# A change to a kernel

A Trainium2 kernel in raw Bass. Each change is traced through the code before it is run; then its result is given, and at the end why.

## The inputs

From the reference program:

~~~python
kernel_name = 'mk_xattn_ffn_d2_seqx_r4_8ca3ec'
~~~

The reference program's inputs, by name, type and shape:

~~~text
x: float32 [64, 128, 256]
ctx_1024: float32 [64, 128, 256]
L0_xattn_Wq: float32 [256, 256]
L0_xattn_bq: float32 [256]
L0_xattn_Wk: float32 [256, 256]
L0_xattn_bk: float32 [256]
L0_xattn_Wv: float32 [256, 256]
L0_xattn_bv: float32 [256]
L0_xattn_Wo: float32 [256, 256]
L0_xattn_bo: float32 [256]
L0_ffn_ln1_w: float32 [256]
L0_ffn_ln1_b: float32 [256]
L0_ffn_ln2_w: float32 [256]
L0_ffn_ln2_b: float32 [256]
L0_ffn_smha_sim: float32 [256, 8]
L0_ffn_smha_gates: float32 [8]
L0_ffn_q_proj: float32 [8, 256, 128]
L0_ffn_k_proj: float32 [8, 256, 128]
L0_ffn_v_proj: float32 [8, 256, 128]
L0_ffn_o_proj: float32 [8, 128, 256]
L0_ffn_moe_sim: float32 [256, 8]
L0_ffn_moe_gates: float32 [8]
L0_ffn_w1: float32 [8, 256, 256]
L0_ffn_w2: float32 [8, 256, 256]
L1_xattn_Wq: float32 [256, 256]
L1_xattn_bq: float32 [256]
L1_xattn_Wk: float32 [256, 256]
L1_xattn_bk: float32 [256]
L1_xattn_Wv: float32 [256, 256]
L1_xattn_bv: float32 [256]
L1_xattn_Wo: float32 [256, 256]
L1_xattn_bo: float32 [256]
L1_ffn_router_w: float32 [8, 256]
L1_ffn_router_b: float32 [8]
L1_ffn_expert_w: float32 [8, 256, 256]
L1_ffn_expert_b: float32 [8, 256]
~~~

## The kernel

This version passes the check below. Parts that the changes do not touch are left out, as marked.

~~~python
from collections import namedtuple
from contextlib import ExitStack
import numpy as np
import concourse.bass as bass
from concourse import mybir
F32 = mybir.dt.float32
F32R = mybir.dt.float32r
BF16 = mybir.dt.bfloat16
ALU = mybir.AluOpType
ACT = mybir.ActivationFunctionType
AX = mybir.AxisListType
P = 128
C = 256
KT = C // P
H = 16
# ... lines 16 to 18 left out
UH = 4
UNITS = H // UH
LN_EPS = 1e-5
HIDDEN = 1e30
CHUNK = 8
LARGEST = 3e38
class Named:
    pass
def named(**values):
    return namedtuple("named", values)(*values.values())
def wait(eng, sem, value):
    if isinstance(value, int) and value <= 0:
        return
    eng.wait_ge(sem, value)
def is_(index, value):
    return isinstance(index, int) and index == value
def mm3(pe, out, left, right, first, last):
    pe.matmul(out, left[0], right[0], start=first, stop=False)
    pe.matmul(out, left[1], right[0], start=False, stop=False)
    return pe.matmul(out, left[0], right[1], start=False, stop=last)
def clear(nc, sems):
    with nc.Block() as block:
        @block.sync
        def _(sp):
            for sem in sems:
                sp.sem_clear(sem)
# ... lines 45 to 50 stand in the diff
            bits = np.array([rest], np.float32).view(np.uint32) & np.uint32(0xFFFF0000)
            out.append(np.float64(bits.view(np.float32)[0]))
            rest = rest - out[-1]
        return out
    count_q, count_k = np.zeros((P, P)), np.zeros((P, P))
    for j in range(UNITS):
        half, quarter = k % 2 == j // 2, k % 4 == j
        more = 1.5 if j % 2 == j // 2 else 2.0
        for r, (mine, times) in enumerate(((half, 2.0), (quarter, more))):
# ... lines 60 to 70 stand in the diff
        "euler": np.full((P, 2, E), np.e),
    }
ROWS = [(f"{L}_xattn_{n}", C) for L in ("L0", "L1") for n in ("bv", "bo")] + [
    (f"L0_ffn_{n}", C) for n in ("ln1_w", "ln1_b", "ln2_w", "ln2_b")] + [
    ("L0_ffn_smha_gates", E), ("L0_ffn_moe_gates", E), ("L1_ffn_router_b", E)]
COLUMNS = [(f"{L}_xattn_{n}", 1) for L in ("L0", "L1") for n in ("bq", "bk")] + [
    ("L0_ffn_smha_sim", E), ("L0_ffn_moe_sim", E), ("L1_ffn_router_w", E)]
def layouts(a):
    on_partitions = lambda w: w.reshape(KT, P, -1).transpose(1, 0, 2).reshape(P, -1)
    def score_order(w):
        return w.reshape(-1, UNITS, 2, 2, D).transpose(0, 2, 1, 3, 4).reshape(w.shape)
    def value_order(w):
        return w.reshape(-1, 2, 2, UH, D).transpose(0, 2, 1, 3, 4).reshape(w.shape)
    def output_order(w):
        return w.reshape(KT, 2, UH, D, C).transpose(0, 2, 1, 3, 4).reshape(C, C)
    def attention_weights(wq, wk, wv, wo):
        return np.concatenate([on_partitions(w) for w in (score_order(wq), score_order(wk), value_order(wv),
                                                          output_order(wo))], 1)
    a = dict(a)
    for L in ("L0", "L1"):
        for n in ("bq", "bk"):
            a[f"{L}_xattn_{n}"] = score_order(a[f"{L}_xattn_{n}"])
        a[f"{L}_xattn_bv"] = value_order(a[f"{L}_xattn_bv"])
    n_seq = a["ctx_1024"].shape[0]
    ctx = a["ctx_1024"].reshape(n_seq // 2, 2, P, KT, P).transpose(0, 4, 3, 1, 2).reshape(n_seq // 2, P, KT * 2 * P)
    L0, L1 = ([a[f"{L}_xattn_{n}"] for n in ("Wq", "Wk", "Wv", "Wo")] for L in ("L0", "L1"))
    qkv = np.concatenate([a[f"L0_ffn_{n}_proj"] for n in "qkv"], 2)
    columns = {**a, "L1_ffn_router_w": a["L1_ffn_router_w"].T}
    expert_b = np.zeros((P, C), a["L1_ffn_expert_b"].dtype)
    expert_b[:E] = a["L1_ffn_expert_b"]
    return {
        "x": a["x"], "ctx": ctx,
        "constants": np.concatenate([c.reshape(P, -1).astype(np.float32) for c in constants().values()], 1),
        "rows": np.concatenate([a[n] for n, _ in ROWS]),
        "columns": np.concatenate([on_partitions(columns[n]) for n, _ in COLUMNS], 1),
        "expert_b": expert_b,
        "weights0": attention_weights(*(w.T for w in L0)),
        "weights1": np.concatenate([on_partitions(w) for w in qkv] + [w for w in a["L0_ffn_o_proj"]], 1),
        "weights2": np.concatenate([on_partitions(w) for n in ("w1", "w2") for w in a[f"L0_ffn_{n}"]], 1),
        "weights3": attention_weights(*L1),
        "weights4": np.concatenate([on_partitions(w.T) for w in a["L1_ffn_expert_w"]], 1),
    }
def prepare(nc, S, name, pieces=(), norms=0):
    hi_done = S.sem(f"{name}_hi")
    lo_done = S.sem(f"{name}_lo")
    step = S.sem(f"{name}_step")
    root = S.sem(f"{name}_root")
# ... lines 118 to 128 left out
        def _(act):
            def rounds(some):
                for _, (hi, _, src) in some:
                    act.activation(hi, src, ACT.Copy).then_inc(hi_done, 1)
            rounds(parts[0])
            if norms >= 1:
                act.wait_ge(step, FIRST_VAR)
                act.activation(S.root[:], S.var[:], ACT.Sqrt).then_inc(root, 1)
            rounds(parts[1])
            if norms >= 2:
                act.wait_ge(step, SECOND_VAR)
                act.activation(S.root[:], S.var[:], ACT.Sqrt).then_inc(root, 1)
            rounds(parts[2])
        @block.vector
        def _(dve):
            done = [0]
            def then(ins):
                done[0] += 1
                ins.then_inc(step, 1)
                dve.wait_ge(step, done[0])
            diff, var = S.rstd2, S.var
            if norms >= 1:
                then(dve.tensor_tensor(S.mean[:], even[:, :, 1], odd[:, :, 1], ALU.add))
                then(dve.tensor_tensor(diff[:], even[:, :, 1], odd[:, :, 1], ALU.subtract))
                then(dve.tensor_scalar(S.mean[:], S.mean[:], 0.5, None, ALU.mult))
                then(dve.tensor_tensor(diff[:], diff[:], diff[:], ALU.mult))
                then(dve.tensor_tensor(var[:], even[:, :, 2], odd[:, :, 2], ALU.add))
                then(dve.tensor_scalar(diff[:], diff[:], 0.25, LN_EPS, ALU.mult, ALU.add))
                then(dve.scalar_tensor_tensor(var[:], var[:], 1.0 / C, diff[:], ALU.mult, ALU.add))
            rests(dve, parts[0], False)
            if norms >= 1:
                dve.wait_ge(root, 1)
                then(dve.reciprocal(S.rstd[:], S.root[:]))
            if norms >= 2:
                then(dve.tensor_scalar(var[:], var[:], LN_EPS, None, ALU.subtract))
                then(dve.tensor_tensor(var[:], var[:], S.rstd[:], ALU.mult))
                then(dve.tensor_tensor(var[:], var[:], S.rstd[:], ALU.mult))
                then(dve.tensor_scalar(var[:], var[:], LN_EPS, None, ALU.add))
            rests(dve, parts[1], False)
            if norms >= 2:
                dve.wait_ge(root, 2)
                then(dve.reciprocal(S.rstd2[:], S.root[:]))
                then(dve.tensor_tensor(S.rstd2[:], S.rstd2[:], S.rstd[:], ALU.mult))
            rests(dve, parts[2], False)
        @block.gpsimd
        def _(pool):
            for some in parts:
                rests(pool, some, True)
# ... lines 177 to 179 left out
def attention(nc, S, L, ctx_dram, W, bias, counted, load_next):
    NP = S.n_seq // 2
    UP = 2 * UNITS
    with ExitStack() as mem:
        def sb(name, shape, dt=F32):
            return mem.enter_context(nc.sbuf_tensor(f"{L}_{name}", shape, dt))
        own_sems = []
        def sem(name):
            own_sems.append(mem.enter_context(nc.semaphore(f"{L}_{name}")))
            return own_sems[-1]
# ... lines 190 to 196 left out
        v_pad = sb("v_pad", [P, 2, 2, 2, 2 * UH, 32])
        probs = sb("probs", [P, 2, UH, P])
        probsT = sb("probsT", [P, 2, UH, P])
        neg_max = sb("neg_max", [P, UNITS, UH])
        sums, recip = sb("sums", [P, 2, KT, UH, 2]), sb("recip", [P, 2, KT, UH * 2])
        recip_wide = sb("recip_wide", [P, 2, KT, UH * 2 * D])
        o_raw, o_sb = sb("o_raw", [P, 2, 2, KT * P]), sb("o", [P, KT * P])
        oT = [sb("oT_hi", [P, 2, KT, P], F32R), sb("oT_lo", [P, 2, KT, P], F32R)]
        score_bank = [S.bank[u].rearrange("p (h k) -> p h k", h=UH) for u in range(UNITS)]
        pT_ps = S.bank[4].rearrange("p (h k) -> p h k", h=UH)
# ... lines 207 to 210 left out
        ctx_loaded = [sem("ctx_even_loaded"), sem("ctx_odd_loaded")]
        n_ready, bo_added, x_done = sem("n_ready"), sem("bo_added"), sem("x_done")
        tn_ready, nhi_ready, nlo_ready = sem("tn_ready"), sem("nhi_ready"), sem("nlo_ready")
        chi_ready, clo_ready = sem("chi_ready"), sem("clo_ready")
        q_made, k_made, v_made, y_made = sem("q_made"), sem("k_made"), sem("v_made"), sem("y_made")
        q_ready, kT_ready, v_ready, v_cleared = sem("q_ready"), sem("kT_ready"), sem("v_ready"), sem("v_cleared")
        halves_ready = sem("halves_ready")
        scores_ready, max_ready, exp_done = sem("scores_ready"), sem("max_ready"), sem("exp_done")
        pT_made, pT_ready, pv_done, o_kept = sem("pT_made"), sem("pT_ready"), sem("pv_done"), sem("o_kept")
        recip_done, recip_spread, recip_turned = sem("recip_done"), sem("recip_spread"), sem("recip_turned")
        o_done, o_ready, stats_done = sem("o_done"), sem("o_ready"), sem("stats_done")
        more = lambda p, ahead: not any(is_(p, NP - 1 - d) for d in range(ahead))
# ... lines 223 to 231 left out
        with nc.Block() as block:
            @block.sync
            def _(sp):
                def load(p, b):
                    wait(sp, clo_ready, p - 1)
                    sp.dma_start(ctx_in[:, b], ctx_dram[bass.ds(p, 1)].rearrange("n p c -> (n p) c")
                                 ).then_inc(ctx_loaded[b], 16)
                load(0, 0)
                load(1, 1)
                next_loaded = load_next(sp)
                if NP > 4:
                    with sp.Fori(1, NP // 2 - 1) as i:
                        for b in range(2):
                            load(2 * i + b, b)
                for b in range(2):
                    load(NP - 2 + b, b)
                wait(sp, *next_loaded)
            @block.tensor
            def _(pe):
                def turn_n(p):
                    wait(pe, n_ready, p + 1)
                    wait(pe, nlo_ready, p)
                    for k in range(KT):
                        for s in range(2):
                            last = pe.transpose(nT_ps[:, k, s * P:(s + 1) * P],
                                                normed[:, s, k * P:(k + 1) * P], S.ident[:])
# ... lines 258 to 272 left out
                                   [w[:, 2, k, :] for w in (W.hi, W.lo)], k == 0, k == KT - 1)
                    last.then_inc(v_made, 1)
                def project_q(p, m):
                    if m == 0:
                        pe.wait_ge(nlo_ready, p + 1)
                        pe.wait_ge(v_ready, p + 1)
                    for k in range(KT):
                        last = mm3(pe, turn_ps[:, m, :], [w[:, 0, k, m * P:(m + 1) * P] for w in (W.hi, W.lo)],
                                   [t[:, k, :] for t in nT], k == 0, k == KT - 1)
                    last.then_inc(q_made, 1)
                def project_o(p, s):
                    if s == 0:
                        pe.wait_ge(o_ready, 2 * p + 2)
                        if is_(p, NP - 1) or is_(p, NP - 2):
                            pe.wait_ge(q_ready, NP)
                            pe.wait_ge(kT_ready, NP)
                            wait(pe, x_done, p)
                        else:
                            pe.wait_ge(q_ready, p + 3)
                            if is_(p, NP - 3):
                                pe.wait_ge(kT_ready, NP)
                            else:
                                pe.wait_ge(kT_ready, p + 4)
                    for k in range(KT):
# ... lines 297 to 311 stand in the diff
                    if counted:
                        for u in range(UNITS):
                            at = slice(32 * u, 32 * u + 32)
                            pe.matmul(score_bank[u], S.count_q16[at, :],
                                      S.count_k16[at, :].unsqueeze(1).broadcast_to([32, UH, P]),
                                      start=False, stop=True, skip_group_check=True)
                    for i in range(UH):
                        m, e = divmod(i, 2)
                        for u in range(UNITS):
                            at = slice(32 * u, 32 * u + 32)
                            last = pe.matmul(score_bank[u][:, i, :], q_half[at, e, m, s * P:(s + 1) * P],
                                             kT[at, b, m, s * P:(s + 1) * P], start=False, stop=True,
                                             skip_group_check=True)
                    last.then_inc(scores_ready, 1)
                def turn_p(p, k):
                    wait(pe, exp_done, UP * p + k + 1)
                    wait(pe, pT_ready, UP * p + k)
                    if k == UP - 1:
                        if more(p, 2):
                            pe.wait_ge(nlo_ready, p + 3)
                    for i in range(UH):
                        last = pe.transpose(pT_ps[:, i, :], probs[:, k % 2, i, :], S.ident[:])
                    last.then_inc(pT_made, 1)
                def times_v(p, b, k):
                    s, u = divmod(k, UNITS)
                    m, e = divmod(u, 2)
                    wait(pe, pT_ready, UP * p + k + 1)
                    if u == 0:
                        wait(pe, o_kept, 2 * p + s - 1)
                    if k == 0:
                        pe.wait_ge(v_ready, p + 1)
                    for i in range(UH):
                        last = pe.matmul(o_ps[s][32 * i:32 * (i + 1), 0, m, :], v_pad[:, b, s, e, UH * m + i, :],
                                         probsT[:, k % 2, i, :], start=u == 0, stop=True, skip_group_check=True)
                    last.then_inc(pv_done, 1)
                def turn_recip(p, s):
                    pe.wait_ge(recip_spread, 2 * p + s + 1)
                    for m in range(KT):
                        last = pe.transpose(o_ps[s][:, 1, m, :], recip_wide[:, s, m, :], S.ident[:])
                    last.then_inc(recip_turned, 1)
                def step(p, b):
                    for s in range(2):
                        before = (p, b, 0) if s else (p - 1, 1 - b, 1)
                        score(p, b, s)
                        exists = s == 1 or not is_(p, 0)
                        if exists:
                            turn_p(before[0], UNITS * before[2] + UNITS - 1)
                        if s == 0 and more(p, 1):
                            project_v(p + 1, 1 - b, 0)
                        if s == 1 and more(p, 2):
# ... lines 362 to 372 stand in the diff
                                if s == 1 and more(p, 2):
                                    project_k(p + 2, b, 1)
                            else:
                                if s == 0 and more(p, 1):
                                    project_q(p + 1, u - 1)
                                if s == 1 and not is_(p, 0):
                                    project_o(p - 1, u - 1)
                            if s == 1 and u == 2 and more(p, 2):
# ... lines 381 to 386 stand in the diff
                for s in range(2):
                    project_v(0, 0, s)
                for m in range(KT):
                    project_q(0, m)
                pe.wait_ge(q_made, 2)
                turn_n(1)
                for m in range(KT):
                    project_k(1, 1, m)
                pairs(pe, step)
                turn_p(NP - 1, UP - 1)
                times_v(NP - 1, 1, UP - 1)
                turn_recip(NP - 1, 1)
                for s in range(2):
                    project_o(NP - 1, s)
            @block.scalar
            def _(act):
                def round_n(p):
                    act.wait_ge(tn_ready, p + 1)
                    wait(act, q_made, 2 * p)
                    act.activation(nT[0][:], nT_ps, ACT.Copy).then_inc(nhi_ready, 1)
                def round_c(p, b):
                    act.wait_ge(ctx_loaded[b], 8 * (p - b) + 16)
                    wait(act, v_made, 2 * (p - 1))
# ... lines 410 to 417 left out
                def exps(p, k):
                    s, u = divmod(k, UNITS)
# ... lines 420 to 423 left out
                    for i in range(UH):
                        last = act.activation(probs[:, k % 2, i, :], score_bank[u][:, i, :], ACT.Exp,
# ... lines 426 to 428 left out
                def keep_o(p, s):
                    n = 2 * p + s
                    act.wait_ge(pv_done, UP * p + (s + 1) * UNITS)
# ... lines 432 to 435 left out
                def step(p, b):
                    if more(p, 2):
                        round_c(p + 2, b)
                    for u in range(UNITS):
                        exps(p, u)
                    if not is_(p, 0):
                        keep_o(p - 1, 1)
                    if more(p, 1):
                        keep_q(p + 1)
                    for u in range(UNITS):
                        exps(p, UNITS + u)
                    keep_o(p, 0)
                    if more(p, 2):
# ... lines 449 to 457 left out
            def _(dve):
# ... lines 459 to 474 left out
                def keep_v(p, b):
                    dve.wait_ge(v_made, 2 * p + 2)
                    wait(dve, pv_done, UP * (p - 1))
                    for e in range(2):
                        half = slice(e * P, (e + 1) * P)
# ... lines 480 to 485 left out
                def row_max(p, k):
                    dve.wait_ge(scores_ready, 2 * p + k // UNITS + 1)
                    u = k % UNITS
                    dve.tensor_reduce(neg_max[:, u, :], score_bank[u], AX.X, ALU.min).then_inc(max_ready, 1)
# ... lines 490 to 493 left out
                def invert(p, s):
                    dve.wait_ge(exp_done, UP * p + (s + 1) * UNITS)
                    dve.reciprocal(recip[:, s], sums[:, s].rearrange("p m h e -> p m (h e)")).then_inc(recip_done, 1)
                def spread(p, s):
                    dve.wait_ge(recip_done, 2 * p + s + 1)
                    wait(dve, recip_turned, 2 * p + s - 1)
                    dve.tensor_copy(recip_wide[:, s].rearrange("p m (g d) -> p (m g) d", d=D),
                                    recip[:, s].rearrange("p m g -> p (m g)").unsqueeze(2).broadcast_to(
                                        [P, KT * 2 * UH, D])).then_inc(recip_spread, 1)
                def residual(p):
                    dve.wait_ge(y_made, 2 * p + 2)
                    dve.wait_ge(bo_added, p + 1)
                    two = S.x[:, bass.ds(2 * p, 2), :]
                    dve.tensor_tensor(two, token_ps, two, ALU.add).then_inc(x_done, 1)
                def stats(p):
                    dve.wait_ge(x_done, p + 1)
                    for s in range(2):
                        n = 2 * p + s
                        last = dve.bn_stats(S.stats[:, n, :], S.x[:, n, :])
                    last.then_inc(stats_done, 1)
                def step(p, b):
                    for s in range(2):
                        before = (p, 0) if s else (p - 1, 1)
                        exists = s == 1 or not is_(p, 0)
                        if exists:
                            invert(*before)
# ... lines 520 to 529 stand in the diff
                            keep_k(p + 2, b)
                        keep_p(p, UNITS * s + 1)
                        if s == 0 and more(p, 2):
                            norm(p + 2)
                        if s == 0 and not (is_(p, 0) or is_(p, 1)):
                            stats(p - 2)
                        keep_p(p, UNITS * s + 2)
                        if s == 1 and not is_(p, 0):
                            residual(p - 1)
                        if s == 1 and more(p, 2):
                            rest_n(p + 2)
                norm(0)
                dve.memset(v_pad[:], 0.0).then_inc(v_cleared, 1)
                rest_n(0)
                keep_k(0, 0)
                dve.wait_ge(v_cleared, 1)
                keep_v(0, 0)
                norm(1)
                rest_n(1)
                keep_k(1, 1)
                pairs(dve, step)
                invert(NP - 1, 1)
                keep_p(NP - 1, UP - 1)
                spread(NP - 1, 1)
# ... lines 554 to 556 left out
                dve.wait_ge(stats_done, NP)
            @block.gpsimd
            def _(pool):
# ... lines 560 to 563 left out
                def split_q(p):
# ... lines 565 to 567 left out
                    for e in range(2):
                        last = pool.tensor_tensor(q_half[:, e].rearrange("p k t -> p (k t)"), flat,
                                                  S.head_half[:, e:e + 1].broadcast_to([P, KT * 2 * P]), ALU.mult)
# ... lines 571 to 587 left out
                def step(p, b):
                    if more(p, 2):
                        rest_c(p + 2, b)
                    if not is_(p, 0):
                        normalize(p - 1, 0)
                    add_bo(p)
                    if not is_(p, 0):
                        normalize(p - 1, 1)
                    if more(p, 1):
# ... lines 597 to 604 left out
def gate_weights(nc, S, name, G):
    step, squares, root = (S.sem(f"{name}_{n}") for n in ("step", "squares", "root"))
    with nc.sbuf_tensor(f"{name}_ones", [P, P], F32) as ones, nc.Block() as block:
        @block.vector
        def _(dve):
            n = [0]
            def then(ins):
                n[0] += 1
                ins.then_inc(step, 1)
                dve.wait_ge(step, n[0])
            dve.memset(ones[:], 1.0)
            then(dve.tensor_tensor(G.work[:], G.sim[:], G.sim[:], ALU.mult))
            dve.wait_ge(squares, 1)
            then(dve.tensor_copy(G.norm[:], S.bank[0][:, 0:E]))
            then(dve.tensor_tensor(G.norm[:], S.bank[0][:, E:2 * E], G.norm[:], ALU.add))
            dve.wait_ge(root, 1)
            then(dve.tensor_scalar(G.norm[:], G.norm[:], 1e-12, None, ALU.max))
            then(dve.reciprocal(G.norm[:], G.norm[:]))
            then(dve.tensor_tensor(G.sim[:], G.sim[:], G.norm[:].unsqueeze(1).broadcast_to([P, KT, E]), ALU.mult))
            hi, lo = G.split[:, :, 0:E], G.split[:, :, E:2 * E]
            then(dve.tensor_copy(hi, G.sim[:]))
            then(dve.tensor_tensor(lo, G.sim[:], hi.bitcast(F32), ALU.subtract))
            dve.wait_ge(root, 2)
            then(dve.tensor_scalar(G.gates[:], G.gates[:], 1.0, None, ALU.add))
            then(dve.reciprocal(G.gates[:], G.gates[:]))
        @block.tensor
        def _(pe):
            pe.wait_ge(step, 1)
            pe.matmul(S.bank[0][:, 0:KT * E], ones[:], G.work[:].rearrange("p k e -> p (k e)"),
                      start=True, stop=True).then_inc(squares, 1)
        @block.scalar
        def _(act):
            act.wait_ge(step, 3)
            act.activation(G.norm[:], G.norm[:], ACT.Sqrt).then_inc(root, 1)
            act.activation(G.gates[:], G.gates[:], ACT.Exp, scale=-1.0).then_inc(root, 1)
# ... lines 640 to 650 left out
def gate_chain(dve, step, index, at):
    n = [at]
# ... lines 653 to 707 left out
def mixture_attention(nc, S, L, W, G, ln_w, ln_b, hs_dram, load_next):
    NS = S.n_seq
    Q3 = 3 * HID
    with ExitStack() as mem:
        def sb(name, shape, dt=F32):
            return mem.enter_context(nc.sbuf_tensor(f"{L}_{name}", shape, dt))
        own_sems = []
        def sem(name):
            own_sems.append(mem.enter_context(nc.semaphore(f"{L}_{name}")))
            return own_sems[-1]
# ... lines 718 to 742 left out
        names = ("n_made scaled n_ready squared guarded rooted tn_ready nhi_ready nlo_ready dots_made "
# ... lines 744 to 746 left out
                 "o_odd_added y_ready hs_ready x_added stats_done").split()
        M = named(**{n: sem(n) for n in names})
        hs_stored = [sem("hs_even_stored"), sem("hs_odd_stored")]
        has = lambda s, ahead: not any(is_(s, NS - 1 - d) for d in range(ahead))
        with nc.Block() as block:
            @block.sync
            def _(sp):
                next_loaded = load_next(sp)
                def step(s, b):
                    sp.wait_ge(M.hs_ready, s + 1)
                    sp.dma_start(hs_dram[bass.ds(s, 1)].rearrange("s t c -> (s t) c"), hs[:, b]
                                 ).then_inc(hs_stored[b], 16)
                parities(sp, NS, step)
                for b in range(2):
                    sp.wait_ge(hs_stored[b], 8 * NS)
                wait(sp, *next_loaded)
            @block.tensor
            def _(pe):
                def turn_n(s, b):
                    pe.wait_ge(M.n_ready, s + 1)
                    wait(pe, M.gate_step, GATE_STEPS * (s - 1) + 2)
                    for k in range(KT):
                        last = pe.transpose(nT_ps[:, k, :], normed[:, b, k * P:(k + 1) * P], S.ident[:])
# ... lines 770 to 783 left out
                def turn_qk(s, b):
                    pe.wait_ge(M.qkv_ready, s + 1)
                    wait(pe, M.alo_ready, s)
                    for n in range(2):
                        last = pe.transpose(qkT_ps[:, n, :], qkv[:, b, n * HID:(n + 1) * HID], S.ident[:])
# ... lines 789 to 793 left out
                def turn_p(s):
                    pe.wait_ge(M.exp_done, s + 1)
                    wait(pe, M.pT_ready, s)
                    pe.transpose(pT_ps, probs[:], S.ident[:]).then_inc(M.pT_made, 1)
# ... lines 798 to 800 left out
                def turn_a(s):
                    pe.wait_ge(M.attn_ready, s + 1)
                    pe.transpose(aT_ps, attn[:], S.ident[:]).then_inc(M.aT_made, 1)
# ... lines 804 to 813 left out
                def step(s, b):
                    first, one, two = is_(s, 0), has(s, 1), has(s, 2)
# ... lines 816 to 843 left out
            def _(act):
# ... lines 845 to 896 left out
                def step(s, b):
                    first, one, two = is_(s, 0), has(s, 1), has(s, 2)
# ... lines 899 to 929 left out
            def _(dve):
# ... lines 931 to 942 left out
                def gate_first(s):
                    dve.wait_ge(M.dots_made, s + 1)
                    dve.wait_ge(M.rooted, s + 1)
                    gate_before(S, dve, T, G, dots_ps.unsqueeze(1), M.gate_step, s)
# ... lines 947 to 969 left out
                def row_max(s):
# ... lines 971 to 973 left out
                    dve.tensor_tensor_reduce(masked[:], scores, S.hidden[:], 1.0, LARGEST, ALU.add, ALU.min, neg_max[:]
# ... lines 975 to 990 left out
                def weigh_out(s, b, n):
                    dve.wait_ge(M.o_even_made, 2 * s + n // 2 + 1)
                    for i in range(2):
                        at = 4 * s + n + i
# ... lines 995 to 998 left out
                        wait(dve, M.o_even_added, at)
                        dve.scalar_tensor_tensor(hs_even[:], o_bank[0][:, i, :], rw_out[:, b, 2 * n + i:2 * n + i + 1],
                                                 (hs_even if n or i else y)[:], ALU.mult, ALU.add).then_inc(M.o_even_added, 1)
                def finish(s, b):
# ... lines 1003 to 1008 left out
                    dve.bn_stats(seq_stats[:], hs[:, b, :]).then_inc(M.stats_done, 1)
                    dve.wait_ge(M.stats_done, s + 1)
                    dve.tensor_copy(S.stats[:, s, :], seq_stats[:])
                def step(s, b):
                    first, one, two, three = is_(s, 0), has(s, 1), has(s, 2), has(s, 3)
# ... lines 1014 to 1019 left out
                    if not (first or is_(s, 1)):
# ... lines 1021 to 1060 left out
            def _(pool):
# ... lines 1062 to 1082 left out
                def step(s, b):
                    first, one, two, three = is_(s, 0), has(s, 1), has(s, 2), has(s, 3)
                    if three:
                        affine(s + 3, 1 - b)
                    if not (first or is_(s, 1)):
# ... lines 1088 to 1113 left out
def mixture_mlp(nc, S, L, W, G, ln_w, ln_b, hs_dram, load_next):
    NS = S.n_seq
    NP = NS // 2
    with ExitStack() as mem:
        def sb(name, shape, dt=F32):
            return mem.enter_context(nc.sbuf_tensor(f"{L}_{name}", shape, dt))
        own_sems = []
        def sem(name):
            own_sems.append(mem.enter_context(nc.semaphore(f"{L}_{name}")))
            return own_sems[-1]
# ... lines 1124 to 1137 left out
        names = ("n_made scaled n_ready squared guarded rooted tn_ready nhi_ready nlo_ready dots_made gate_step gate_exp "
                 "gate_ready up_made inter_ready ihi_ready ilo_ready down_made added stats_done").split()
        M = named(**{n: sem(n) for n in names})
        hs_loaded = [sem("hs_even_loaded"), sem("hs_odd_loaded")]
        has = lambda p, ahead: not any(is_(p, NP - 1 - d) for d in range(ahead))
        with nc.Block() as block:
            @block.sync
            def _(sp):
                def step(p, b):
                    wait(sp, M.n_made, p - 1)
                    sp.dma_start(hs[:, b], hs_dram[bass.ds(2 * p, 2)].rearrange("s t c -> t s c")
                                 ).then_inc(hs_loaded[b], 16)
                for p in range(2):
                    step(p, p)
                next_loaded = load_next(sp)
                parities(sp, NP, step, begin=2)
                wait(sp, *next_loaded)
            @block.tensor
            def _(pe):
                def turn_n(p):
                    pe.wait_ge(M.n_ready, p + 1)
                    wait(pe, M.nlo_ready, p)
                    for k in range(KT):
                        for s in range(2):
                            last = pe.transpose(nT_ps[:, k, s * P:(s + 1) * P], normed[:, s, k * P:(k + 1) * P], S.ident[:])
# ... lines 1163 to 1189 left out
                def step(p, b):
                    for e in range(E):
# ... lines 1192 to 1194 left out
                        elif not is_(p, 0):
# ... lines 1196 to 1205 left out
            def _(act):
                def round_n(p, b):
                    act.wait_ge(M.tn_ready, p + 1)
                    wait(act, M.up_made, E * (p - 1))
                    act.activation(nT[0][:, b], nT_ps, ACT.Copy).then_inc(M.nhi_ready, 1)
                def squares(p):
                    act.wait_ge(M.n_ready, p + 1)
                    wait(act, M.guarded, p)
                    for s in range(2):
                        last = act.activation(square[:, s], normed[:, s, :], ACT.Square, accum_out=T.square_sum[:, s:s + 1])
                    last.then_inc(M.squared, 1)
                def gelu(p, e):
                    n = E * p + e
                    act.wait_ge(M.up_made, n + 1)
                    wait(act, M.ilo_ready, n - 1)
                    wait(act, M.down_made, n - 1)
                    act.activation(inter[:, e % 2], up_bank[e % 2], ACT.Gelu).then_inc(M.inter_ready, 1)
                    act.activation(iT[0][:, e % 2].rearrange("p k t -> p (k t)"), up_bank[e % 2], ACT.Gelu).then_inc(M.ihi_ready, 1)
                def step(p, b):
                    for e in range(E):
                        gelu(p, e)
                        if has(p, 1):
                            if e == 1:
                                round_n(p + 1, 1 - b)
                            if e == 2:
                                squares(p + 1)
                round_n(0, 0)
                squares(0)
                parities(act, NP, step)
            @block.vector
            def _(dve):
# ... lines 1237 to 1275 left out
                def finish(p, b):
                    dve.wait_ge(M.added, 2 * E * (p + 1))
                    for s in range(2):
                        dve.bn_stats(seq_stats[:, s, :], total[:, b, s, :]).then_inc(M.stats_done, 1)
                    dve.tensor_copy(S.x[:, bass.ds(2 * p, 2), :], total[:, b])
                    dve.wait_ge(M.stats_done, 2 * p + 2)
                    dve.tensor_copy(S.stats[:, bass.ds(2 * p, 2), :], seq_stats[:])
                def step(p, b):
                    for e in range(E):
# ... lines 1285 to 1287 left out
                        elif not is_(p, 0):
                            add(p - 1, 1 - b, E - 1)
                        if e == 1:
                            if not is_(p, 0):
# ... lines 1292 to 1313 left out
            def _(pool):
                def root(p):
                    pool.wait_ge(M.guarded, p + 1)
                    wait(pool, M.gate_step, GATE_STEPS * (p - 1) + 2)
                    pool.tensor_tensor(T.rnorm[:], T.squared[:], S.minus_half[:, 0:T.n], ALU.pow).then_inc(M.rooted, 1)
                def gate_exp(p):
                    pool.wait_ge(M.gate_step, GATE_STEPS * p + GATE_BEFORE)
                    pool.tensor_tensor(T.exp[:], S.euler[:], T.shifted[:], ALU.pow).then_inc(M.gate_exp, 1)
                def affine(p):
                    pool.wait_ge(M.n_made, p + 1)
                    wide = lambda t: t[:].unsqueeze(1).broadcast_to([P, 2, C])
                    pool.tensor_tensor(normed[:], normed[:], wide(ln_w), ALU.mult).then_inc(M.scaled, 1)
                    pool.wait_ge(M.scaled, p + 1)
                    pool.tensor_tensor(normed[:], normed[:], wide(ln_b), ALU.add).then_inc(M.n_ready, 1)
                def step(p, b):
                    if has(p, 1):
                        root(p + 1)
                        gate_exp(p + 1)
                    if has(p, 2):
                        affine(p + 2)
                affine(0)
                root(0)
                gate_exp(0)
                affine(1)
                parities(pool, NP, step)
        clear(nc, own_sems)
def routed_experts(nc, S, L, W, R, out_dram):
    NP = S.n_seq // 2
    SLOTS = E
    with ExitStack() as mem:
        def sb(name, shape, dt=F32):
            return mem.enter_context(nc.sbuf_tensor(f"{L}_{name}", shape, dt))
        own_sems = []
        def sem(name):
            own_sems.append(mem.enter_context(nc.semaphore(f"{L}_{name}")))
            return own_sems[-1]
# ... lines 1350 to 1365 left out
        M = named(**{n: sem(n) for n in names})
        stored = [sem("even_stored"), sem("odd_stored")]
        has = lambda p, ahead: not any(is_(p, NP - 1 - d) for d in range(ahead))
        STEPS = 9
        with nc.Block() as block:
            @block.sync
            def _(sp):
                def step(p, b):
                    sp.wait_ge(M.result_ready, 2 * p + 2)
                    sp.dma_start(out_dram[bass.ds(2 * p, 2)].rearrange("s t c -> t s c"), result[:, b]
                                 ).then_inc(stored[b], 16)
                parities(sp, NP, step)
                for b in range(2):
                    sp.wait_ge(stored[b], 8 * NP)
            @block.tensor
            def _(pe):
                def turn_n(p):
                    pe.wait_ge(M.n_ready, p + 1)
                    wait(pe, M.nlo_ready, p)
                    for k in range(KT):
                        for s in range(2):
                            last = pe.transpose(nT_ps[:, k, s * P:(s + 1) * P], normed[:, s, k * P:(k + 1) * P], S.ident[:])
# ... lines 1388 to 1395 left out
                def turn_gate(p, b):
                    pe.wait_ge(M.gate_ready, p + 1)
                    wait(pe, M.gT_ready, p)
                    for s in range(2):
                        last = pe.transpose(gateT_ps[:, s, :], gate[:, b, s, :], S.ident[:])
# ... lines 1401 to 1476 left out
            def _(dve):
# ... lines 1478 to 1487 left out
                wide = lambda t: t[:].unsqueeze(2).broadcast_to([P, 2, E])
                def chain(p, at):
                    n = [at]
# ... lines 1491 to 1495 left out
                def gate_first(p):
# ... lines 1497 to 1499 left out
                    tt(partial[:], dots_ps[:, :, E:2 * E], R.bias[:].unsqueeze(1).broadcast_to([P, 2, E]), ALU.add
# ... lines 1501 to 1545 left out
                def step(p, b):
                    for t in range(SLOTS):
                        if t % 2 == 0:
                            weigh(p, b, t)
                        if t == 1:
                            if not is_(p, 0):
# ... lines 1552 to 1573 left out
            @block.gpsimd
            def _(pool):
                def step(p, b):
                    for s in range(2):
                        q = 2 * p + s
                        for k in range(3):
                            pool.wait_ge(M.odd_read, 4 * q + k + 2)
                            wait(pool, M.odd_added, 3 * q + k)
                            pool.tensor_tensor(odd[:, s, :], odd[:, s, :], part[:, s, k, :], ALU.add).then_inc(M.odd_added, 1)
                parities(pool, NP, step)
        clear(nc, own_sems)
def setup(nc, S, a):
    loaded = S.sem("setup_loaded")
    S.x_loaded = [S.sem(f"x{n}_loaded") for n in range(S.n_seq // CHUNK)]
    with nc.Block() as block:
        @block.sync
        def _(sp):
            sp.dma_start(S.raw[:, 0:4 * KT * C], a["weights0"]).then_inc(loaded, 16)
            sp.dma_start(S.columns[:], a["columns"]).then_inc(loaded, 16)
            sp.dma_start(S.rows[:], a["rows"].partition_broadcast(P)).then_inc(loaded, 16)
            sp.dma_start(S.constants[:], a["constants"]).then_inc(loaded, 16)
            sp.dma_start(S.expert_b[:], a["expert_b"]).then_inc(loaded, 16)
            for n, chunk_loaded in enumerate(S.x_loaded):
                at = slice(n * CHUNK, (n + 1) * CHUNK)
# ... lines 1598 to 1604 stand in the diff
            for n, loaded in enumerate(S.x_loaded):
                dve.wait_ge(loaded, 16)
                for s in range(n * CHUNK, (n + 1) * CHUNK):
# ... lines 1608 to 1620 stand in the diff
            return mem.enter_context(nc.sbuf_tensor(name, shape, dt))
        S = Named()
        S.n_seq = a["x"].shape[0]
        S.sem = lambda name: mem.enter_context(nc.semaphore(name))
        S.bank = [mem.enter_context(nc.psum_tensor(f"bank{n}", [P, 512], F32))[:] for n in range(8)]
        S.x = sb("x_all", [P, S.n_seq, C])
        S.stats = sb("stats", [P, S.n_seq, 6])
        S.mean, S.var, S.root = (sb(n, [P, S.n_seq]) for n in ("mean", "var", "root"))
# ... lines 1629 to 1636 stand in the diff
            return [tile[:, int(e) - w:int(e)] for e, w in zip(ends, widths)]
        shapes = {n: c.shape[1:] for n, c in constants().items()}
        widths = [int(np.prod(s)) for s in shapes.values()]
# ... lines 1640 to 1646 stand in the diff
        S.columns = sb("columns", [P, KT * sum(w for _, w in COLUMNS)])
        column = dict(zip([n for n, _ in COLUMNS], parts(S.columns, [KT * w for _, w in COLUMNS])))
        by_expert = lambda name: column[name].rearrange("p (k e) -> p k e", k=KT)
        def gate(name):
            return named(sim=by_expert(f"{name}_sim"), work=sb(f"{name}_work", [P, KT, E]), norm=sb(f"{name}_norm", [P, E]),
                         split=sb(f"{name}_split", [P, KT, 2 * E], F32R)[:], gates=row[f"{name}_gates"])
        B = {L: named(q=column[f"{L}_bq"], k=column[f"{L}_bk"], v=row[f"{L}_bv"], o=row[f"{L}_bo"])
             for L in ("L0_xattn", "L1_xattn")}
        ln1, ln2 = ((row[f"L0_ffn_{n}_w"], row[f"L0_ffn_{n}_b"]) for n in ("ln1", "ln2"))
        attention_gate, mlp_gate = gate("L0_ffn_smha"), gate("L0_ffn_moe")
        R = named(raw=by_expert("L1_ffn_router_w"), split=sb("router_split", [P, KT, 2 * E], F32R)[:],
                  bias=row["L1_ffn_router_b"], expert_b=S.expert_b)
        hs_dram = nc.dram_tensor("hs", a["x"].shape, F32).ap()
        def weights(own, name, shape):
            return [own.enter_context(nc.sbuf_tensor(f"{name}_{part}", shape, F32R)) for part in ("hi", "lo")]
        weights_loaded = [S.sem(f"weights{n}_loaded") for n in range(5)]
        def load(n):
            def start(dma):
                source = a[f"weights{n}"]
                dma.dma_start(S.raw[:, 0:source.shape[1]], source).then_inc(weights_loaded[n], 16)
                return weights_loaded[n], 16
            return start
        setup(nc, S, a)
# ... lines 1670 to 1711 left out
def store(nc, S, out):
    stored = S.sem("out_stored")
    with nc.Block() as block:
        @block.sync
        def _(sp):
            sp.dma_start(out.rearrange("s t c -> t s c"), S.x[:]).then_inc(stored, 16)
            sp.wait_ge(stored, 16)
def kernel(**inputs):
# ... lines 1720 to 1723 left out
    for name, value in layouts({n: np.asarray(v) for n, v in inputs.items()}).items():
        value = np.ascontiguousarray(value)
# ... lines 1726 to 1730 left out
~~~

## The check

Each version is built for the chip and then run in the instruction-level simulator with its race detector on. The run must end, and the outputs must be finite and agree with the reference within bounds. A version can fail by a data race, a semaphore race, a deadlock, NaN or inf, wrong values, a read of memory that it has not written, or a refusal by the build. The simulator fills memory that was never written with NaN and refuses most reads of bytes that still belong to an earlier tile. The race detector takes semaphore waits and drains, with what follows from them, as order. Queue order serves between TensorE's matmuls and transposes, except in the row-tile case below; on another engine it does not order a compute instruction's write after an earlier compute instruction's read, whatever the distance. It also counts as data races, when nothing orders them, two engines on one PSUM bank and 32-partition quadrant, reads included; two matmuls from different row tiles of one tiling mode into one bank and quadrant; and two Pool instructions in which different Q7 cores both read or both write the same 16 partitions, the cores being counted from each operand's start partition. A wait on an engine's compute instruction covers its earlier compute instructions. Most reads of SBUF or PSUM bytes last written under another tensor's name are refused, padding included.

## Change 1, to the kernel above

~~~diff
--- before.py
+++ after.py
@@ -45,6 +45,11 @@
 def constants():
     k = np.arange(P)
     causal = k[:, None] <= k[None, :]
+    block, at = k % 64, np.arange(P)
+    mine = block[:, None] == at[None, :] // 2
+    hide_q = np.where(mine, np.where(at % 2 > 0, 2.0 ** -20, 2.0 ** 63)[None, :], 0.0)
+    hide_k = np.where(mine, np.where(at % 2 > 0, 2.0 ** -20, 0.0)[None, :], 0.0)
+    hide_k = np.where(block[:, None] < at[None, :] // 2, 2.0 ** 63, hide_k)
     def thirds(v):
         out, rest = [], np.float64(v)
         for _ in range(3):
@@ -60,11 +65,16 @@
             for n, part in enumerate(thirds(-np.log(times))):
                 count_q[32 * j + 3 * r + n] = mine
                 count_k[32 * j + 3 * r + n] = mine * part
+    def packed(v):
+        bits = v.astype(np.float32).view(np.uint32) >> np.uint32(16)
+        return np.ascontiguousarray(bits.astype(np.uint16)).view(np.float32)
     return {
         "ident": np.eye(P),
         "hidden": np.where(causal.T, 0.0, HIDDEN),
-        "count_q": count_q,
-        "count_k": count_k,
+        "hide_q": packed(hide_q),
+        "hide_k": packed(hide_k),
+        "count_q": packed(count_q),
+        "count_k": packed(count_k),
         "head_half": (k[:, None] // D % 2 == np.arange(2)[None, :]) * -D ** -0.5,
         "rank": np.tile(np.arange(E, 0, -1), (P, 2, 1)),
         "minus_half": np.full((P, 2), -0.5),
@@ -297,15 +307,12 @@
                         last = mm3(pe, token_ps[:, s, :], [t[:, s, k, :] for t in oT],
                                    [w[:, 3, k, :] for w in (W.hi, W.lo)], k == 0, k == KT - 1)
                     last.then_inc(y_made, 1)
-                def hide(u):
-                    pe.matmul(score_bank[u], S.ident16[:], S.hidden16[:].unsqueeze(1).broadcast_to([P, UH, P]),
-                              start=True, stop=True)
                 def score(p, b, s):
                     wait(pe, exp_done, UP * p + UNITS * s)
-                    if is_(p, 0) and s == 0:
-                        for u in range(UNITS - 1):
-                            hide(u)
-                    hide(UNITS - 1)
+                    for u in range(UNITS):
+                        at = slice(64 * (u % 2), 64 * (u % 2) + 64)
+                        pe.matmul(score_bank[u], S.hide_q16[at, :],
+                                  S.hide_k16[at, :].unsqueeze(1).broadcast_to([64, UH, P]), start=True, stop=True)
                     if s == 0:
                         pe.wait_ge(halves_ready, p + 1)
                         pe.wait_ge(kT_ready, p + 1)
@@ -362,11 +369,8 @@
                             project_k(p + 2, b, 0)
                         if exists:
                             times_v(before[0], before[1], UNITS * before[2] + UNITS - 1)
-                            turn_recip(before[0], before[2])
                         for u in range(UNITS - 1):
                             turn_p(p, UNITS * s + u)
-                            if s == 0 or more(p, 1):
-                                hide(u)
                             if u == 0:
                                 if s == 0 and more(p, 1):
                                     project_v(p + 1, 1 - b, 1)
@@ -381,6 +385,8 @@
                                 pe.wait_ge(pT_ready, UP * p + UNITS * s + u + 1)
                                 turn_n(p + 2)
                             times_v(p, b, UNITS * s + u)
+                            if u == 1 and exists:
+                                turn_recip(before[0], before[2])
                 turn_n(0)
                 for m in range(KT):
                     project_k(0, 0, m)
@@ -520,10 +526,11 @@
                         row_max(p, UNITS * s)
                         if exists:
                             keep_p(before[0], UNITS * before[1] + UNITS - 1)
-                            spread(*before)
                         for u in range(1, UNITS):
                             row_max(p, UNITS * s + u)
                         keep_p(p, UNITS * s)
+                        if exists:
+                            spread(*before)
                         if s == 0 and more(p, 1):
                             keep_v(p + 1, 1 - b)
                         if s == 1 and more(p, 2):
@@ -1598,7 +1605,7 @@
                 sp.dma_start(S.x[:, at, :], a["x"][at].rearrange("s t c -> t s c")).then_inc(chunk_loaded, 16)
             sp.wait_ge(loaded, 5 * 16)
 def first_stats(nc, S):
-    stats_done, mask_made = S.sem("first_stats_done"), S.sem("mask_made")
+    stats_done = S.sem("first_stats_done")
     with nc.Block() as block:
         @block.vector
         def _(dve):
@@ -1608,13 +1615,6 @@
                     last = dve.bn_stats(S.stats[:, s, :], S.x[:, s, :])
                 last.then_inc(stats_done, 1)
             dve.wait_ge(stats_done, len(S.x_loaded))
-        @block.gpsimd
-        def _(pool):
-            pool.tensor_copy(S.ident16[:], S.ident).then_inc(mask_made, 1)
-            pool.tensor_copy(S.hidden16[:], S.hidden).then_inc(mask_made, 1)
-            pool.tensor_copy(S.count_q16[:], S.count_q).then_inc(mask_made, 1)
-            pool.tensor_copy(S.count_k16[:], S.count_k).then_inc(mask_made, 1)
-            pool.wait_ge(mask_made, 4)
 def program(nc, a, out, phases=5):
     with ExitStack() as mem:
         def sb(name, shape, dt=F32):
@@ -1629,8 +1629,6 @@
         S.rstd, S.rstd2 = sb("rstd", [P, S.n_seq]), sb("rstd2", [P, S.n_seq])
         S.raw = sb("raw_weights", [P, 2 * E * KT * C])
         S.carrier = sb("carrier", [P, 2])
-        S.ident16, S.hidden16, S.count_q16, S.count_k16 = (
-            sb(n, [P, P], BF16) for n in ("ident16", "hidden16", "count_q16", "count_k16"))
         S.expert_b = sb("expert_bias", [P, C])
         def parts(tile, widths):
             ends = np.cumsum(widths)
@@ -1640,7 +1638,8 @@
         S.constants = sb("constants", [P, sum(widths)])
         c = dict(zip(shapes, parts(S.constants, widths)))
         S.ident, S.hidden, S.head_half, S.minus_half = c["ident"], c["hidden"], c["head_half"], c["minus_half"]
-        S.count_q, S.count_k = c["count_q"], c["count_k"]
+        S.hide_q16, S.hide_k16, S.count_q16, S.count_k16 = (
+            c[n].bitcast(BF16) for n in ("hide_q", "hide_k", "count_q", "count_k"))
         S.rank, S.euler = (c[n].rearrange("p (s e) -> p s e", e=E) for n in ("rank", "euler"))
         S.rows = sb("rows", [P, sum(w for _, w in ROWS)])
         row = dict(zip([n for n, _ in ROWS], parts(S.rows, [w for _, w in ROWS])))
~~~

### Trace

1. The hunks in order.
- `constants`: adds `hide_q`, `hide_k`, [128,128].
- `packed`: keeps the top 16 bits and views them as float32; four constants become [128,64].
- `score`: `hide` goes; four K=64 matmuls into banks 0 to 3, rows 0:64 or 64:128, `start=True`.
- PE `step`: `turn_recip` leaves its place after the first `times_v`; the `hide(u)` after `turn_p` goes.
- PE `step`: `turn_recip` returns after `times_v` at u == 1. It writes `o_ps[s][:, 1]` and touches `recip_spread`, `recip_turned`.
- DVE `step`: `spread` moves behind `row_max` 1 to 3 and `keep_p(p, UNITS * s)`.
- `first_stats`: `mask_made` and the Pool block go.
- `program`: four BF16 tiles go; the `*16` names become bitcasts of `S.constants`.

2. Operands. `packed` turns [128,128] uint16 into [128,64] float32, so `widths` is 64 each. `astype(np.float32)` in `layouts` leaves the bits unchanged. Column offsets: `ident` 0, `hidden` 128, `hide_q` 256, `hide_k` 320, `count_q` 384, `count_k` 448, all 4-byte aligned. The bitcast gives 128 bf16 per partition. Both matmul operands are bf16 in SBUF and start on the same partition, 0 or 64. The output is 4 × 128 = 512 fp32, one bank. The bytes come from `sp.dma_start(S.constants[:], ...)` under the same tensor name, and `sp.wait_ge(loaded, 5 * 16)` covers all five DMAs on that semaphore. The only wait removed is `pool.wait_ge(mask_made, 4)`, which guarded the removed copies. SBUF use falls.

3. Mask values. Is out[q,k] = Σ_r hide_q[r,q] · hide_k[r,k] still causal? Only r = q // 2 (mod 64) is nonzero in column q, in either half. Write j = q // 2.
- q = 0: factor 2^63. k = 0, 1 lie in block 0: hide_k is 0 and 2^-20, giving 0 and 2^43. k ≥ 2: 2^126.
- q = 1: factor 2^-20. k = 0 gives 0, k = 1 gives 2^-40, k ≥ 2 gives 2^43.
- q = 64: j = 32; k < 64 has neither `mine` nor `block < at // 2`, so 0; k = 64 gives 0, k = 65 gives 2^43.
- q = 127: k = 126 gives 0, k = 127 gives 2^-40.

Scores are negated through `head_half`, and `row_max` takes `ALU.min`, so a large positive value hides. 2^126 ≈ 8.5e37 is below the fp32 maximum, and there is one nonzero term per sum. Powers of two survive truncation. `thirds` already clears the low 16 bits, and `count_q` is 0 or 1. The 2^-40 on odd diagonals is negligible. The scale of the Exp is in left-out lines. The mask is right and finite.

4. Mask writes against readers. `wait(pe, exp_done, UP * p + UNITS * s)` is 0, 4, 8, … 8·NP − 4. At (0,1) it covers exps 0 to 3, the ScalarE readers of banks 0 to 3. Exp needs `neg_max` from `row_max`; that wait sits in left-out lines 420 to 423. From the second half step on, the new writes are later than the old `hide(u)` for u < 3 and at the same place for u = 3, behind a wait at least as high.

5. Row tiles into one bank. The Trainium skill, PSUM — Partial Sum Buffer, warns that different row tiles must not write one bank at once. Neighbours in the new loop: rows 0:64 write banks 0 and 2, rows 64:128 write banks 1 and 3. No bank gets two 64-row tiles. What follows into bank u is the 32-row tile at 32u, which is another tiling mode; the check counts pairs of one mode. Bank 1 does take rows 64:128 and then rows 32:64, and bank 2 rows 0:64 and then 64:96, with only queue order between them at s = 1. The Trainium skill does not say what holds across modes. A 64-row write to bank u next comes one `score` later, from the same tile. Each `start=True` writes all 512 columns on 128 partitions, so the `start=False` matmuls add onto set bits.

6. New `turn_recip` place against `o_ps`. In step (p,s) it writes `o_ps[1-s]`; `times_v` in the loop writes `o_ps[s]`. Could a later `start=u == 0` come first? The next one into `o_ps[1-s]` is at u = 0 of the following half step, after the transpose in PE order. No `times_v` accumulation into `o_ps[1-s]` is open then: its last part, u = 3, ran before the loop. The bits cleared by the transpose harm no group.

7. Who else touches that bank? `keep_o` waits `pv_done ≥ UP * p + (s + 1) * UNITS`; its other lines (432 to 435) are left out, as is `normalize`. On ScalarE, `keep_o(p, 0)` follows exps 4 to 7 and `keep_o(p - 1, 1)` follows exps 0 to 3. A bank conflict with the transpose is excluded if `keep_o` waits on `recip_turned`; the printed lines do not decide it. The next steps test that wait for cycles.

8. PE and DVE, step (0,1). `turn_recip(0,0)` needs `recip_spread ≥ 1`. DVE order: `invert(0,0)` (exp_done ≥ 4), `row_max(0,4)` (scores_ready ≥ 2), `keep_p(0,3)`, `row_max` 5 to 7, `keep_p(0,4)`, `spread(0,0)`. `keep_p(0,4)` needs `turn_p(0,4)`, issued at u = 0, before the transpose at u = 1. PE reaches `turn_recip` only after `times_v(0,5)`, which waits `pT_ready ≥ 6`, that is `keep_p(0,5)`, behind `spread` on DVE. Between them stand `keep_k(2,0)` and `project_k(2,0,1)`, at u = 0, unmoved. `spread` waits `recip_turned ≥ 2p + s − 1`: −1, 0, then 1 for (1,0), issued in step (1,1), long after `turn_recip(0,0)`. No cycle.

9. PE and ScalarE. If `keep_o(0,0)` needs `recip_turned ≥ 1`, PE needs only exps up to 5 to get there, which precede it. `keep_o(0,1)` comes after exps 8 to 11; `turn_recip(0,1)` in step (1,0) needs `turn_p(1,1)`, exp_done ≥ 10. `times_v(1,0)` waits `o_kept ≥ 1`, from `keep_o(0,0)`, after `turn_recip(0,0)` of the earlier half step. `times_v(1,4)` waits `o_kept ≥ 2`, likewise met. `project_o(0,0)` in step (1,1) waits `o_ready ≥ 2`, whose source `turn_recip(0,1)` is already issued. All resolvable.

10. `recip` and counts. `invert(1,0)` rewrites `recip[:, 0]`, read by `spread(0,0)`. Is the read ordered first? `invert(1,0)` waits exp_done ≥ 12; those exps follow `score(1,0)`, which follows `pe.wait_ge(recip_spread, 1)` on PE. That chain of waits orders it. `recip_wide[:, s]` is guarded by the `recip_turned` wait. Last trip: step (NP−1,1) turns (NP−1,0), the tail spreads and turns (NP−1,1); both semaphores end at 2·NP, incremented in the same order as before.

11. Weighing. No fault follows from the printed lines. The riskiest new access is the 64-row mask matmul followed by 32-row tiles into the same bank; `at = slice(64 * (u % 2), ...)` keeps one 64-row tile per bank, and `wait(pe, exp_done, ...)` holds it behind the readers. Second is the later transpose beside `keep_o`, which depends on unseen lines. The forecast is a pass, with a PSUM data race as the remaining risk.

Verdict before the run: it passes the check (chance of passing: 70 in 100).

### Result

The version passed the check.

## Why change 1 passed

A near version produced NaN or inf:

~~~text
NonfiniteError: unnamed has 16000 nonfinite elements, 24.4140625%
~~~

From that version to this one:

~~~diff
--- before.py
+++ after.py
@@ -46,9 +46,9 @@
     k = np.arange(P)
     causal = k[:, None] <= k[None, :]
-    block, at = k % 32, np.arange(P)
-    hide_q = np.where(block[:, None] == at[None, :] // 4, 2.0 ** (126 - 70 * (at % 4))[None, :], 0.0)
-    inside = np.where(at % 4 > 0, 2.0 ** (70 * (at % 4) - 166), 0.0)
-    hide_k = np.where(block[:, None] == at[None, :] // 4, inside[None, :], 0.0)
-    hide_k = np.where(block[:, None] < at[None, :] // 4, 2.0 ** 126, hide_k)
+    block, at = k % 64, np.arange(P)
+    mine = block[:, None] == at[None, :] // 2
+    hide_q = np.where(mine, np.where(at % 2 > 0, 2.0 ** -20, 2.0 ** 63)[None, :], 0.0)
+    hide_k = np.where(mine, np.where(at % 2 > 0, 2.0 ** -20, 0.0)[None, :], 0.0)
+    hide_k = np.where(block[:, None] < at[None, :] // 2, 2.0 ** 63, hide_k)
     def thirds(v):
         out, rest = [], np.float64(v)
@@ -311,7 +311,7 @@
                     wait(pe, exp_done, UP * p + UNITS * s)
                     for u in range(UNITS):
-                        at = slice(32 * u, 32 * u + 32)
+                        at = slice(64 * (u % 2), 64 * (u % 2) + 64)
                         pe.matmul(score_bank[u], S.hide_q16[at, :],
-                                  S.hide_k16[at, :].unsqueeze(1).broadcast_to([32, UH, P]), start=True, stop=True)
+                                  S.hide_k16[at, :].unsqueeze(1).broadcast_to([64, UH, P]), start=True, stop=True)
                     if s == 0:
                         pe.wait_ge(halves_ready, p + 1)
~~~

The place most likely to break was the new mask product. The deciding rule is arithmetic on the code's constants: every `hide_q[r,q] * hide_k[r,k]` must stay below 2^128, where fp32 overflows, and a hidden one must still be large.

`2.0 ** 63` on both sides caps the product at 2^126, with one nonzero term per sum. The smallest hidden value is 2^43.

The near version used blocks of four on 32 rows. `hide_q` was `2.0 ** (126 - 70 * (at % 4))`, that is 2^126, 2^56, 2^-14, 2^-84, and later blocks of `hide_k` held `2.0 ** 126`. The products are 2^252, 2^182, 2^112 and 2^42; the first two are inf.

Query block j has 124 − 4j later keys, 1984 summed over j = 0 to 31. Two overflowing queries per block give 3968. Inside a block, a query with `at % 4` of 0 against a key with 3 gives 2^(126+44) = 2^170, 32 more. That is 4000 per head and 16000 over `UH` = 4 heads, in a bank of 128 × 512 = 65536 elements: 24.4140625%, as the message says. The "unnamed" tensor is therefore likely the output of a mask matmul into `score_bank[u]`.

Blocks of two need 64 rows, hence `at = slice(64 * (u % 2), 64 * (u % 2) + 64)`. Behaviour on the chip: not run.

The trace in hindsight. Step 3 decided it: 2^126 is finite, with one nonzero term per sum. Step 11 ranked the row tiles as the riskiest place, while the near run broke on the mask's range.

Steps 3 (scale of the Exp), 4 (the wait of `exps` on `row_max`), 7 and 9 (`keep_o`, `normalize`) rested on left-out lines. The pass settles for the simulator that the later `turn_recip` meets no unordered access on its bank, and that a 64-row tile followed by a 32-row tile into one bank is not counted. For the chip that pair is not run, and the Trainium skill, PSUM — Partial Sum Buffer, warns about different row tiles on one bank, with a measured case only for tiles of one tiling mode.

To carry over. When a mask is built as a matmul of two power-of-two factor matrices, add the exponents for every class of query and key pair: the largest sum must stay below 128 for the fp32 output, and the smallest hidden one must still outweigh the scores.
